# A change to a kernel

A Trainium2 kernel in raw Bass. Each change is traced through the code before it is run; then its result is given, and at the end why.

## The inputs

From the reference program:

~~~python
kernel_name = 'mk_cond_resid_d4_seqx_r4_1e3813'
~~~

The reference program's inputs, by name, type and shape:

~~~text
x: float32 [16, 256, 256]
cond_1024: float32 [16, 256]
L0_cond_Wx: float32 [256, 256]
L0_cond_Wh: float32 [256, 256]
L0_cond_b: float32 [256]
L1_cond_Wx: float32 [256, 1024]
L1_cond_Wh: float32 [256, 1024]
L1_cond_b: float32 [1024]
L2_cond_gate_w: float32 [768, 4]
L2_cond_gate_b: float32 [4]
L2_cond_time_w: float32 [256, 8]
L2_cond_time_b: float32 [8]
L2_cond_ew1: float32 [4, 256, 1024]
L2_cond_eb1: float32 [4, 1024]
L2_cond_ew2: float32 [4, 1024, 256]
L2_cond_eb2: float32 [4, 256]
L2_cond_sw1: float32 [256, 1024]
L2_cond_sb1: float32 [1024]
L2_cond_sw2: float32 [1024, 256]
L2_cond_sb2: float32 [256]
L3_cond_base_up: float32 [256, 256]
L3_cond_base_down: float32 [256, 256]
L3_cond_ln_gamma: float32 [256]
L3_cond_ln_beta: float32 [256]
L3_cond_W1: float32 [256, 256]
L3_cond_bias1: float32 [256]
L3_cond_W2: float32 [256, 8192]
L3_cond_bias2: float32 [8192]
~~~

## The kernel

This version passes the check below. Parts that the changes do not touch are left out, as marked.

~~~python
from contextlib import ExitStack
import concourse.bass as bass
from concourse import mybir
F32 = mybir.dt.float32
F16 = mybir.dt.float16
I32 = mybir.dt.int32
ALU = mybir.AluOpType
ACT = mybir.ActivationFunctionType
AX_X = mybir.AxisListType.X
P = 128
B, T, D = 16, 256, 256
C = D // P
U = 16
NB = T // U
G = 8
E = 4
SHARED = E
F = 1024
M = F // P
R = 8
K3 = 3 * R
Q = 4
HI, LO = 0, 1
S_RNN = 64.0
S_LSTM = 64.0
S_W1 = 256.0
S_W2 = 256.0
S_AD = 64.0
S_LOW = 8.0
HEAD, WRIST = T // 3, 2 * (T // 3)
SEGMENTS = [(0, HEAD), (HEAD, WRIST), (WRIST, T)]
FO_TILES = [2, 3, 4, 5]
IG_TILES = [0, 1, 6, 7]
def build_program(nc, a, out, scratch):
    ctx = ExitStack()
    with ctx:
        def sb(name, shape, dt):
            return ctx.enter_context(nc.sbuf_tensor(name, shape, dt))
        def sem(name):
# ... lines 40 to 54 stand in the diff
        id64 = sb("id64", [P, P], F16)
        XR = seq[:, 10240:11264].rearrange("p (h c t b) -> p h c t b", h=2, c=C, t=U)
# ... lines 57 to 104 left out
        st = sb("st", [B, 4], F32)
        lnwb = GH[0:B].rearrange("b i h n -> b (i h n)").bitcast(F32)
        gamma, beta = lnwb[:, 0:D], lnwb[:, D:2 * D]
        lnT = sb("lnT", [P, C, B], F32)
# ... lines 109 to 141 stand in the diff
            pe_fo pe_ig a_fo a_ig v_fc v_ig v_c2 v_cell a_tc v_hh v_h2 v_hl v_x2
            pe_h a_g v_gh v_gl pe_d pe_y v_y
            pe_mod v_seg v_oh v_wm v_idx v_ln a_ln v_route v_own p_b1 p_bias pe_w2 v_low pe_row a_row v_row
            pe_ad v_ad v_x3 pe_e0 pe_e1 v_e0 v_e1 a_e0 a_e1 v_w0 v_w1 a_x3 p_x3
# ... lines 146 to 179 stand in the diff
            for b in range(3):
# ... lines 181 to 186 left out
        @block.sync
# ... lines 188 to 227 stand in the diff
                sp.dma_start(out[bass.ds(b, 1), :, :].rearrange("o (k p) d -> p (o k) d", p=P),
                             y4[:, slot]).then_inc(s[f"st_out{slot}"], 16)
            def step(b, slot, prev, this, next1, next2):
                if next2:
                    sp.wait_ge(s["pe_e1"], b + 1)
# ... lines 233 to 241 left out
        def _(pool):
# ... lines 243 to 310 left out
            def x3_lo(b, slot):
                pool.wait_ge(s["a_x3"], b + 1)
                x = X[:, :, bass.ds(b, 1), :].rearrange("p c o t -> p c (o t)")
                TT(X3[:, slot, LO], x, X3[:, slot, HI], ALU.subtract).then_inc(s["p_x3"], 1)
            x3_lo(0, 0)
            adapter_steps(pool, step)
# ... lines 317 to 337 stand in the diff
                for dst, src in small:
# ... lines 339 to 369 stand in the diff
                act.wait_ge(s["pe_r"], n + 1)
# ... lines 371 to 373 left out
                nc.scalar.activation(RH[:, r % 2, HI], z, ACT.Tanh, scale=1 / S_RNN).then_inc(s["a_rh"], 1)
# ... lines 375 to 383 left out
            def lstm_cell(blk, u):
                n = blk * U + u
                act.wait_ge(s["v_c2"], n + 1)
                nc.scalar.activation(tc[:], c2[:], ACT.Tanh, scale=0.5).then_inc(s["a_tc"], 1)
            def gelu(tile, m, scale, bias, banks):
                act.wait_ge(s["pe_h"], tile + 1)
# ... lines 390 to 398 stand in the diff
                        rnn_step(it + 1, u)
                    lstm_cell(it, u)
                    if not first:
# ... lines 402 to 409 stand in the diff
                gelu(NB * M + m, m, 1 / S_W1, sb1[:, m:m + 1], HB)
                if m == 1:
# ... lines 412 to 421 stand in the diff
                    j = n % (2 * M)
# ... lines 423 to 463 left out
        def _(dve):
# ... lines 465 to 479 left out
            dve.wait_ge(s["ld_cond"], 16)
# ... lines 481 to 484 left out
            link(V.reduce_sum(st[:, 2:3], sq[:, :], AX_X))
# ... lines 486 to 492 stand in the diff
            V.tensor_copy(condT[:].rearrange("p c b -> p (c b)"), bank[4][:, 0:C * B]).then_inc(s["v_cond"], 1)
            dve.wait_ge(s["pe_cond"], 2)
            V.tensor_copy(lnT[:].rearrange("p c b -> p (c b)"), bank[4][:, C * B:2 * C * B]).then_inc(s["v_cond"], 1)
            dve.wait_ge(s["v_cond"], 2)
            flat = condT[:].rearrange("p c b -> p (c b)")
# ... lines 498 to 502 left out
            V.tensor_tensor(lasth(LH, LO), cond2[:], lasth(LH, HI), ALU.subtract).then_inc(s["v_cond"], 1)
            dve.wait_ge(s["ld_bias"], 64)
            dve.wait_ge(s["v_const"], 3)
            for lo, hi_, scale in ((0, 3 * D, S_LSTM), (3 * D, 4 * D, 2 * S_LSTM), (4 * D, 5 * D, S_RNN)):
                link(V.tensor_scalar(bias_hi[:, lo:hi_], bias_rows[:, lo:hi_], scale, None, ALU.mult))
                link(V.tensor_copy(bias_pad[0:1, lo:hi_], bias_hi[0:1, lo:hi_]))
# ... lines 509 to 527 stand in the diff
                c, part_ = piece % C, piece // C
                src = X[:, c, :, bass.ds(blk * U, U)]
                dst = [XR[:, h, c].rearrange("p t b -> p b t") for h in (HI, LO)]
                if part_ == 0:
                    V.tensor_copy(dst[HI], src).then_inc(s["v_xr"], 1)
                else:
                    dve.wait_ge(s["v_xr"], blk * 4 + 2)
                    V.tensor_tensor(dst[LO], src, dst[HI], ALU.subtract).then_inc(s["v_xr"], 1)
# ... lines 536 to 558 left out
            def lstm_step(blk, u):
# ... lines 560 to 578 left out
                V.scalar_tensor_tensor(hh, to, 1.0, tc[:], ALU.add, ALU.mult).then_inc(s["v_hh"], 1)
                if not isinstance(n, int) or n > 0:
                    dve.wait_ge(s["v_x2"], n)
                V.scalar_tensor_tensor(h2[:], to, 1.0, tc[:], ALU.add, ALU.mult).then_inc(s["v_h2"], 1)
                dve.wait_ge(s["v_h2"], n + 1)
                dve.wait_ge(s["v_hh"], n + 1)
# ... lines 585 to 597 stand in the diff
            def cut_sums(h):
                if h == HI:
                    dve.wait_ge(s["v_x2p"], 2 * (NB - 1))
# ... lines 601 to 614 left out
            def means2():
# ... lines 616 to 619 left out
                V.tensor_scalar(silu[:], silu[:], 0.25, None, ALU.mult).then_inc(s["v_seg"], 1)
            def modulation():
                dve.wait_ge(s["pe_mod"], 1)
                bias = time_b[:, :].rearrange("p (j o) -> p j o", o=1).to_broadcast([P, 2 * E, B])
                link(V.tensor_tensor(mod[:], zg[:, E:3 * E], bias, ALU.add))
                link(V.tensor_scalar(mod[:, 0:E], mod[:, 0:E], 1.0, None, ALU.add))
# ... lines 626 to 632 stand in the diff
                        extras[u]()
                    if not first:
                        if u == 0:
                            for k in range(3):
                                split_x2(it - 1, k)
# ... lines 638 to 643 stand in the diff
                        split_x(it + 2, (u - 3) // 2)
# ... lines 645 to 651 stand in the diff
            dve.wait_ge(s["v_x2"], T)
            for k in (2, 0, 1):
                split_x2(NB - 1, k)
            dve.wait_ge(s["v_sum"], NB)
# ... lines 656 to 717 left out
            for k in range(2):
# ... lines 719 to 735 stand in the diff
            V.tensor_scalar(down, down, S_AD, None, ALU.mult).then_inc(s["v_ad"], 1)
            def routed_split(i, n):
                split_g((NB + 1) * M + i * (4 * M) + n, n)
            def routed_out(b, k, seg):
                lo, hi_ = SEGMENTS[seg]
# ... lines 741 to 797 left out
        def _(pe):
# ... lines 799 to 809 left out
            last.then_inc(s["pe_cond"], 1)
            pe.wait_ge(s["v_ln"], 2)
            pe.wait_ge(s["v_cond"], 1)
            for c in range(C):
                last = nc.tensor.transpose(bank[4][:, (C + c) * B:(C + c + 1) * B], ln[:, c * P:(c + 1) * P],
# ... lines 815 to 836 stand in the diff
                    z = RB[:, m * 256:(m + 1) * 256]
# ... lines 838 to 890 left out
            def hidden(tile, w, x, bank_, free):
                free()
                for c in range(C):
                    last = three(bank_[:, 0:256], lambda h: w(h, c), lambda h: x(h, c), c == 0, c == C - 1)
                last.then_inc(s["pe_h"], 1)
            def down_(tile, j, w, first, last_, ybank):
                pe.wait_ge(s["v_gl"], tile + 1)
                for c in range(C):
                    last = three(ybank[:, c * 256:(c + 1) * 256], lambda h: w(h, c),
                                 lambda h: GH[:, j % 4, h], first and c == 0, last_)
                last.then_inc(s["pe_d"], 1)
            def shared_hidden(blk, m):
                tile = blk * M + (M + m)
                def free():
# ... lines 905 to 930 stand in the diff
                for e in range(2 * E):
                    for c in range(C):
                        last = MM(bank[4][:, (E + e) * B:(E + e + 1) * B], time_w[:, c, e:e + 1].to_broadcast([P, P]),
                                  silu[:, c * B:(c + 1) * B], start=(e == 0 and c == 0), stop=(c == C - 1),
                                  skip_group_check=True)
                last.then_inc(s["pe_mod"], 1)
            def logits():
                pe.wait_ge(s["v_gate"], 1)
                for e in range(E):
                    for f in range(6):
                        rhs = gate_in[:, f // 2, (f % 2) * B:(f % 2 + 1) * B]
# ... lines 942 to 957 stand in the diff
                    if not last:
                        rnn_step(it + 1, u)
                    elif u == 12:
                        modulation()
                    if u < 8:
                        if u == 0:
                            pe.wait_ge(s["p_x1l"], it * U + U)
                        lstm_x(1, u)
                    elif not last:
                        if u == 8:
                            pe.wait_ge(s["p_x1l"], it * U + (U + G))
                        lstm_x(0, u - 8)
                    if not first:
                        for kind, m in FILL[u]:
                            if kind == "h":
# ... lines 973 to 982 stand in the diff
            block_steps(NB - 1, False, True, False)
            for j in range(M + 2):
                if j < M:
                    shared_hidden(NB - 1, j)
                if j == 0:
# ... lines 988 to 1000 stand in the diff
                for kk in range(C):
                    last = nc.tensor.transpose(bank[5][:, l * 256 + kk * P:l * 256 + (kk + 1) * P],
# ... lines 1003 to 1018 stand in the diff
                k, m = j // M, j % M
# ... lines 1020 to 1026 stand in the diff
                experts = [[expert_of(b, k) for k in range(2)] for b in batches]
# ... lines 1028 to 1091 left out
_order += [("d", M - 2), ("d", M - 1)]
# ... lines 1093 to 1099 stand in the diff
def kernel(**inputs):
# ... lines 1101 to 1105 left out
    for name, value in inputs.items():
        v = _np.ascontiguousarray(value)
# ... lines 1108 to 1114 stand in the diff
~~~

## The check

Each version is built for the chip and then run in the instruction-level simulator with its race detector on. The run must end, and the outputs must be finite and agree with the reference within bounds. A version can fail by a data race, a semaphore race, a deadlock, NaN or inf, wrong values, a read of memory that it has not written, or a refusal by the build. The simulator fills memory that was never written with NaN and refuses most reads of bytes that still belong to an earlier tile.

## Change 1, to the kernel above

~~~diff
--- before.py
+++ after.py
@@ -40,15 +40,19 @@
             return ctx.enter_context(nc.semaphore(name))
         X = sb("X", [P, C, B, T], F32)
         XHL = sb("XHL", [P, 2, C, B, T], F16)
-        WE1 = sb("WE1", [P, E + 1, 2, C, F], F16)
-        WE2 = sb("WE2", [P, E + 1, 2, M, D], F16)
+        WE = sb("WE", [P, 2 * (E + 1), 2, C * F], F16)
+        SW1 = WE[:, 2 * SHARED].rearrange("p h (c f) -> p h c f", c=C)
+        SW2 = WE[:, 2 * SHARED + 1].rearrange("p h (m d) -> p h m d", m=M)
         seq = sb("seq", [P, 12288], F16)
         LW = seq[:, 0:8192].rearrange("p (h w c n) -> p h w c n", h=2, w=2, c=C)
         RW = seq[:, 8192:10240].rearrange("p (h w c n) -> p h w c n", h=2, w=2, c=C)
         stage = [sb(f"stage{i}", [P, 2048], F32) for i in range(2)]
-        brow = WE2[0:64, E - 1].rearrange("p h m d -> p (h m d)")
+        brow = WE[0:64, 2 * SHARED].rearrange("p h n -> p (h n)")
         bias_rows = brow[:, 0:2 * 5 * D].bitcast(F32)
         bias_hi = brow[:, 10 * D:15 * D]
+        before_sw2 = WE[:, 2 * SHARED + 1].rearrange("p h n -> p (h n)").bitcast(F32)
+        rnn_raw = before_sw2[:, 0:2 * C * D].rearrange("p (w c n) -> p w c n", w=2, c=C)
+        AW1 = before_sw2[:, 2 * C * D:3 * C * D].rearrange("p (c n) -> p c n", c=C)
         bias_pad = sb("bias_pad", [P, 5 * D], F16)
         ones_pad = sb("ones_pad", [P, 256], F16)
         idf = sb("idf", [P, P], F32)
@@ -109,33 +113,35 @@
         bias1 = sb("bias1", [P, C], F32)
         hidT = sb("hidT", [P, C, B], F32)
         bias2 = sb("bias2", [P, Q * C, R], F32)
-        AW1 = WE1[:, E - 1, HI].rearrange("p c f -> p (c f)")[:, 0:2 * C * D].bitcast(F32).rearrange(
-            "p (c n) -> p c n", c=C)
         bank = [ctx.enter_context(nc.psum_tensor(f"bank{i}", [P, 512], F32)) for i in range(8)]
         FO, IG = bank[0:2], bank[2:4]
         RB, HB, YB = bank[4], bank[5:7], bank[7]
         mid_bank = [bank[0:2], bank[6:8]]
-        xin = XHL[:].rearrange("p h c b t -> p (h c b t)").bitcast(F32).rearrange("p (n d) -> p n d", d=D)
-        dead = seq[:, 0:8192].bitcast(F32)
-        w2_stage = [seq[:, 4096 * i:4096 * (i + 1)].bitcast(F32).rearrange("p (k n) -> p k n", k=C) for i in range(3)]
+        xhl_flat = XHL[:].rearrange("p h c b t -> p (h c b t)")
+        xin = xhl_flat.bitcast(F32).rearrange("p (s b d) -> p s b d", s=2, b=B)
+        w2_in = [WE[:, g].rearrange("p h n -> p (h n)").bitcast(F32).rearrange("p (c n) -> p c n", c=C)
+                 for g in range(Q * C)]
+        lowT = xhl_flat[:, 2048:4096].bitcast(F32).rearrange("p (g b r) -> p g b r", g=Q * C, b=B)
+        rows = [[XHL[:, h, k, 0:4, P:2 * P] for k in range(2)] for h in (HI, LO)]
+        dead = stage[0]
         down, up, upT = [dead[:, i * C * D:(i + 1) * C * D].rearrange("p (c n) -> p c n", c=C) for i in range(3)]
-        lowT = stage[0][:, 0:Q * D].rearrange("p (g b r) -> p g b r", g=Q * C, b=B)
-        rows = stage[1][:, 0:Q * D].bitcast(F16).rearrange("p (h q d) -> p h q d", h=2, q=Q)
         spare = stage[1][:, Q * D:]
         before = spare[:, 0:256].rearrange("p (j e b) -> p j e b", j=E, e=E)
         wprod = spare[:, 256:640].rearrange("p (k e s b) -> p k e s b", k=2, e=E, s=3)
         tmp_bm = spare[:, 640:896].rearrange("p (k b m) -> p k b m", k=2, b=B)
         tmp_y = spare[:, 896:992].rearrange("p (c n) -> p c n", c=C)
-        low = [stage[0][0:K3, Q * D + 512 * i:Q * D + 512 * (i + 1)].bitcast(F16) for i in range(2)]
-        adead = WE1[:].rearrange("p e h c f -> p (e h c f)")
+        low = [stage[1][0:K3, 512 * i:512 * (i + 1)].bitcast(F16) for i in range(2)]
+        adead = WE[:].rearrange("p j h n -> p (j h n)")
         weff = adead[:, 0:4096].rearrange("p (s q h c n) -> p s q h c n", s=2, q=2, h=2, c=C)
         X3 = adead[:, 4096:6144].rearrange("p (s h c t) -> p s h c t", s=2, h=2, c=C)
         MH = adead[:, 6144:8192].rearrange("p (s h c t) -> p s h c t", s=2, h=2, c=C)
-        fdead = WE2[:].rearrange("p e h m d -> p (e h m d)").bitcast(F32)
+        fdead = adead[:, 8192:16384].bitcast(F32)
         weff_f = fdead[:, 0:2048].rearrange("p (s q c n) -> p s q c n", s=2, q=2, c=C)
         mid = fdead[:, 2048:3072].rearrange("p (s c t) -> p s c t", s=2, c=C)
         y4 = fdead[:, 3072:4096].rearrange("p (s k d) -> p s k d", s=2, k=2)
-        names = """ld_stage0 ld_stage1 ld_x ld_small ld_cond ld_bias ld_w2_0 ld_w2_1 ld_w2_2 ld_updown ld_low0 ld_low1 st_scratch st_out0 st_out1
+        names = """ld_stage0 ld_stage1 ld_small ld_first ld_cond ld_bias ld_rnn
+            ld_x0 ld_x1 ld_x2 ld_x3 ld_x4 ld_x5 ld_x6 ld_x7
+            ld_w2_0 ld_w2_1 ld_w2_2 ld_w2_3 ld_w2_4 ld_w2_5 ld_w2_6 ld_w2_7 ld_updown ld_low0 ld_low1 st_scratch st_out0 st_out1
             a_whi v_wlo g_const v_const pe_x a_x v_x
             pe_cond v_cond a_cond v_gate pe_gate a_gate v_xr v_x2p v_sum
             pe_rx pe_r a_rh  p_rlo p_x1 p_x1h p_x1l
@@ -146,34 +152,30 @@
             pe_id pe_mid a_mid v_mid pe_out a_out""".split()
         s = {n: sem(n) for n in names}
         block = ctx.enter_context(nc.Block())
-        def weight_jobs():
-            wide = lambda x: x.rearrange("(c p) n -> p c n", p=P)
-            jobs = []
-            jobs.append(([(lambda st: st[:, 0:512].rearrange("p (c n) -> p c n", c=C), wide(a["L0_cond_Wx"])),
-                          (lambda st: st[:, 512:1024].rearrange("p (c n) -> p c n", c=C), wide(a["L0_cond_Wh"]))],
-                         [(lambda st: st[:, 0:1024], S_RNN,
-                           *[RW[:, h].rearrange("p w c n -> p (w c n)") for h in (HI, LO)])]))
-            for w, name, scale in ((0, "L1_cond_Wx", S_LSTM), (1, "L1_cond_Wh", S_LSTM / 2)):
-                four = lambda st: st[:, :].rearrange("p (c n) -> p c n", c=C)
-                jobs.append(([(four, wide(a[name]))],
-                             [(lambda st: st[:, :].rearrange("p (c n) -> p c n", c=C)[:, :, 0:3 * D], scale,
-                               *[LW[:, h, w, :, 0:3 * D] for h in (HI, LO)]),
-                              (lambda st: st[:, :].rearrange("p (c n) -> p c n", c=C)[:, :, 3 * D:], 2 * scale,
-                               *[LW[:, h, w, :, 3 * D:] for h in (HI, LO)])]))
-            for e in [SHARED, *range(E)]:
-                w1 = a["L2_cond_sw1"] if e == SHARED else a["L2_cond_ew1"][e]
-                w2 = a["L2_cond_sw2"] if e == SHARED else a["L2_cond_ew2"][e]
-                jobs.append(([(lambda st: st[:, :].rearrange("p (c n) -> p c n", c=C), wide(w1))],
-                             [(lambda st: st[:, :], S_W1,
-                               *[WE1[:, e, h].rearrange("p c n -> p (c n)") for h in (HI, LO)])]))
-                jobs.append(([(lambda st: st[:, :].rearrange("p (m n) -> p m n", m=M), wide(w2))],
-                             [(lambda st: st[:, :], S_W2,
-                               *[WE2[:, e, h].rearrange("p m n -> p (m n)") for h in (HI, LO)])]))
-            return jobs
-        JOBS = weight_jobs()
-        pieces_after = [sum(len(j[1]) for j in JOBS[:n + 1]) for n in range(len(JOBS))]
-        def loads_after(n):
-            return 16 * sum(len(JOBS[i][0]) for i in range(n % 2, n + 1, 2))
+        PIECE = 256
+        N_RNN, N_LSTM, N_MATRIX = 1, 16, 8
+        LSTM_SPLIT = N_RNN + N_LSTM
+        SHARED_SPLIT = LSTM_SPLIT + 2 * N_MATRIX
+        ALL_SPLIT = SHARED_SPLIT + 2 * E * N_MATRIX
+        def rnn_piece():
+            flat = lambda t: t.rearrange("p w c n -> p (w c n)")
+            return flat(rnn_raw), S_RNN, flat(RW[:, HI]), flat(RW[:, LO])
+        def lstm_piece(i):
+            w, c, gate = i // 8, i // 4 % 2, i % 4
+            scale = (S_LSTM, S_LSTM / 2)[w] * (2 if gate == 3 else 1)
+            at = slice(gate * D, (gate + 1) * D)
+            return (stage[w][:, (i % 8) * PIECE:(i % 8 + 1) * PIECE], scale, LW[:, HI, w, c, at], LW[:, LO, w, c, at])
+        def shared_piece(i):
+            w, at = i // N_MATRIX, slice(i % N_MATRIX * PIECE, (i % N_MATRIX + 1) * PIECE)
+            j = 2 * SHARED + w
+            return stage[w][:, at], (S_W1, S_W2)[w], WE[:, j, HI, at], WE[:, j, LO, at]
+        def expert_piece(j, i):
+            at = slice(i * PIECE, (i + 1) * PIECE)
+            part_ = lambda h: WE[:, bass.ds(j, 1), h, at].rearrange("p o n -> p (o n)")
+            return stage[0][:, at], S_W1, part_(HI), part_(LO)
+        EXPERT_WINDOWS = (3, 5, 7, 9, 11, 13, 14, 15)
+        def x_tiles(half, i):
+            return X[:, i % C, 4 * (i // C):4 * (i // C) + 4, half * P:(half + 1) * P]
         def in_slot(b, slot):
             return b * 8 + (16 - 8 * slot)
         def adapter_steps(engine, step):
@@ -188,40 +190,54 @@
         def _(sp):
             with nc.allow_non_contiguous_dma(reason="small tables, once"):
                 sp.dma_start(cond[:, :], a["cond_1024"]).then_inc(s["ld_cond"], 16)
-                for n, (loads, _) in enumerate(JOBS):
-                    if n >= 2:
-                        sp.wait_ge(s["v_wlo"], pieces_after[n - 2])
-                    for view, src in loads:
-                        sp.dma_start(view(stage[n % 2]), src).then_inc(s[f"ld_stage{n % 2}"], 16)
-                    if n == 0:
-                        sp.wait_ge(s["g_const"], 3)
-                        for row in (0, 32):
-                            sp.dma_start(bias_rows[row:row + 1, 0:4 * D],
-                                         a["L1_cond_b"].rearrange("(a n) -> a n", a=1)).then_inc(s["ld_bias"], 16)
-                            sp.dma_start(bias_rows[row:row + 1, 4 * D:5 * D],
-                                         a["L0_cond_b"].rearrange("(a n) -> a n", a=1)).then_inc(s["ld_bias"], 16)
-                w2 = a["L3_cond_W2"].rearrange("(k p) n -> p k n", p=P)
+                wide = lambda w: w.rearrange("(c p) n -> p c n", p=P)
+                def load_x(half, quarter):
+                    some = slice(4 * quarter, 4 * quarter + 4)
+                    sp.dma_start(xin[:, half, some, :], a["x"][some, half * P:(half + 1) * P, :].rearrange("b t d -> t b d")
+                                 ).then_inc(s[f"ld_x{half * 4 + quarter}"], 16)
+                for quarter in range(4):
+                    load_x(0, quarter)
+                for w, name in enumerate(("L0_cond_Wx", "L0_cond_Wh")):
+                    sp.dma_start(rnn_raw[:, w], wide(a[name])).then_inc(s["ld_rnn"], 16)
+                sp.wait_ge(s["g_const"], 3)
+                for row in (0, 32):
+                    sp.dma_start(bias_rows[row:row + 1, 0:4 * D],
+                                 a["L1_cond_b"].rearrange("(a n) -> a n", a=1)).then_inc(s["ld_bias"], 16)
+                    sp.dma_start(bias_rows[row:row + 1, 4 * D:5 * D],
+                                 a["L0_cond_b"].rearrange("(a n) -> a n", a=1)).then_inc(s["ld_bias"], 16)
+                for w, name in enumerate(("L1_cond_Wx", "L1_cond_Wh")):
+                    sp.dma_start(stage[w][:, :].rearrange("p (c n) -> p c n", c=C), wide(a[name])
+                                 ).then_inc(s[f"ld_stage{w}"], 16)
+                for quarter in range(4):
+                    load_x(1, quarter)
                 for g in range(Q * C):
-                    if g == 0:
-                        sp.wait_ge(s["pe_ig"], T)
-                        sp.wait_ge(s["v_hl"], T)
-                    if g >= 3:
-                        sp.wait_ge(s["pe_w2"], g - 2)
-                    sp.dma_start(w2_stage[g % 3], w2[:, :, g * 1024:(g + 1) * 1024]).then_inc(s[f"ld_w2_{g % 3}"], 16)
-                sp.wait_ge(s["pe_w2"], Q * C)
+                    sp.dma_start(w2_in[g], wide(a["L3_cond_W2"])[:, :, g * 1024:(g + 1) * 1024]
+                                 ).then_inc(s[f"ld_w2_{g}"], 16)
+                sp.wait_ge(s["v_wlo"], N_RNN + N_LSTM // 2)
+                sp.dma_start(stage[0][:, :].rearrange("p (c n) -> p c n", c=C), wide(a["L2_cond_sw1"])
+                             ).then_inc(s["ld_stage0"], 16)
+                sp.wait_ge(s["v_wlo"], LSTM_SPLIT)
+                sp.dma_start(stage[1][:, :].rearrange("p (m n) -> p m n", m=M), wide(a["L2_cond_sw2"])
+                             ).then_inc(s["ld_stage1"], 16)
+                for j in range(2 * E):
+                    sp.wait_ge(s["v_wlo"], SHARED_SPLIT + (j - 1) * N_MATRIX if j else LSTM_SPLIT + N_MATRIX)
+                    src = a[("L2_cond_ew1", "L2_cond_ew2")[j % 2]][j // 2]
+                    sp.dma_start(stage[0][:, :].rearrange("p (c n) -> p c n", c=(C, M)[j % 2]), wide(src)
+                                 ).then_inc(s["ld_stage0"], 16)
+                    if j == 0:
+                        sp.wait_ge(s["a_row"], 2)
+                        sp.wait_ge(s["v_row"], 2)
+                        for q in range(Q):
+                            for place, h in enumerate((HI, LO, HI) if q in LEFT else (HI, HI, LO)):
+                                row = rows[h][q // 2][:, q % 2 * 2:q % 2 * 2 + 2, :]
+                                dst = scratch[place, :, q, :].rearrange("n (i d) -> n i d", i=2)
+                                sp.dma_start(dst, row).then_inc(s["st_scratch"], 16)
+                sp.wait_ge(s["v_wlo"], ALL_SPLIT)
                 for dst, name in ((down, "L3_cond_base_down"), (up, "L3_cond_base_up")):
-                    sp.dma_start(dst, a[name].rearrange("(c p) n -> p c n", p=P)).then_inc(s["ld_updown"], 16)
-                sp.wait_ge(s["a_row"], 2)
-                sp.wait_ge(s["v_row"], 2)
-                n_scratch = 0
-                for q in range(Q):
-                    for place, h in enumerate((HI, LO, HI) if q in LEFT else (HI, HI, LO)):
-                        for_b = scratch[:, place * R:(place + 1) * R, q, :]
-                        sp.dma_start(for_b, rows[:, h, q, :]).then_inc(s["st_scratch"], 16)
-                        n_scratch += 1
-                sp.wait_ge(s["st_scratch"], 16 * n_scratch)
+                    sp.dma_start(dst, wide(a[name])).then_inc(s["ld_updown"], 16)
+                sp.wait_ge(s["st_scratch"], N_SCRATCH)
             def load_low(b, slot):
-                sp.dma_start(low[slot], scratch[bass.ds(b, 1), :, :, :].rearrange("o r q d -> (o r) (q d)")
+                sp.dma_start(low[slot], scratch[:, bass.ds(b * R, R), :, :].rearrange("h r q d -> h r (q d)")
                              ).then_inc(s[f"ld_low{slot}"], 16)
             def store_out(b, slot):
                 sp.wait_ge(s["a_out"], b * 2 + 2)
@@ -317,21 +333,20 @@
         @block.scalar
         def _(act):
             act.sem_inc(s["a_g"], M)
-            for b in range(B):
-                act.dma_start(xin[8 * b:8 * b + 8, :, :], a["x"][b].rearrange("(n t) d -> t n d", t=8)
-                              ).then_inc(s["ld_x"], 16)
             with nc.allow_non_contiguous_dma(reason="small tables, once"):
                 cols = lambda name, k: a[name].rearrange("(m p) -> p m", p=P)
+                for dst, src in ((gamma[:, :], a["L3_cond_ln_gamma"].partition_broadcast(B)),
+                                 (beta[:, :], a["L3_cond_ln_beta"].partition_broadcast(B)),
+                                 (bias1[:, :], cols("L3_cond_bias1", C)),
+                                 (AW1[:, :, :], a["L3_cond_W1"].rearrange("(c p) n -> p c n", p=P))):
+                    act.dma_start(dst, src).then_inc(s["ld_first"], 16)
                 small = [(sb1[:, :], cols("L2_cond_sb1", M)), (sb2[:, :], cols("L2_cond_sb2", C)),
-                         (bias1[:, :], cols("L3_cond_bias1", C)),
                          (gate_w[:, :, :], a["L2_cond_gate_w"].rearrange("(f p) e -> p f e", p=P)),
                          (time_w[:, :, :], a["L2_cond_time_w"].rearrange("(c p) e -> p c e", p=P)),
                          (gate_b[:, :], a["L2_cond_gate_b"].partition_broadcast(P)),
                          (time_b[:, :], a["L2_cond_time_b"].partition_broadcast(P)),
                          (bias2[:, :, :], a["L3_cond_bias2"].rearrange("(g p r) -> p g r", p=P, r=R)),
-                         (gamma[:, :], a["L3_cond_ln_gamma"].partition_broadcast(B)),
-                         (beta[:, :], a["L3_cond_ln_beta"].partition_broadcast(B)),
-                         (AW1[:, :, :], a["L3_cond_W1"].rearrange("(c p) n -> p c n", p=P))]
+                         ]
                 small += [(eb1[:, e, :], a["L2_cond_eb1"][e].rearrange("(m p) -> p m", p=P)) for e in range(E)]
                 small += [(eb2[:, e, :], a["L2_cond_eb2"][e].rearrange("(m p) -> p m", p=P)) for e in range(E)]
                 assert len(small) == N_SMALL
@@ -339,31 +354,27 @@
                     act.dma_start(dst, src).then_inc(s["ld_small"], 16)
             act.wait_ge(s["v_ln"], 1)
             nc.scalar.activation(st[:, 1:2], st[:, 3:4], ACT.Sqrt).then_inc(s["a_ln"], 1)
-            done = 0
-            for n, (_, pieces) in enumerate(JOBS):
-                act.wait_ge(s[f"ld_stage{n % 2}"], loads_after(n))
-                for view, scale, hi, _lo in pieces:
-                    if n == len(JOBS) - 2:
-                        act.wait_ge(s["pe_cond"], 3)
-                    if n == len(JOBS) - 1:
-                        act.wait_ge(s["v_const"], 4)
-                    nc.scalar.activation(hi, view(stage[n % 2]), ACT.Copy, scale=scale).then_inc(s["a_whi"], 1)
-                if n == 2:
-                    for j in range(NB):
-                        act.wait_ge(s["pe_x"], j + 1)
-                        src = bank[2 + j % 2][:, 0:256].rearrange("p (n b t) -> p b n t", n=2, b=B)
-                        nc.scalar.activation(X[:, 1, :, j * 16:(j + 1) * 16].rearrange("p b (n t) -> p b n t", n=2),
-                                             src, ACT.Copy).then_inc(s["a_x"], 1)
             for m in range(C):
                 if m == 0:
                     act.wait_ge(s["pe_cond"], 3)
-                    act.wait_ge(s["ld_small"], 16 * N_SMALL)
+                    act.wait_ge(s["ld_first"], 16 * N_FIRST)
                 nc.scalar.activation(hidT[:, m, :], bank[4][:, 64 + m * B:64 + (m + 1) * B], ACT.Gelu,
                                      bias=bias1[:, m:m + 1]).then_inc(s["a_cond"], 1)
             act.wait_ge(s["v_cond"], 1)
             nc.scalar.preload_act_table_set(GELU_TANH_SET)
             nc.scalar.activation(tcond[:, :], condT[:, :, :].rearrange("p c b -> p (c b)"), ACT.Tanh, scale=0.5
                                  ).then_inc(s["a_cond"], 1)
+            def weight_hi(piece):
+                view, scale, hi, _lo = piece
+                nc.scalar.activation(hi, view, ACT.Copy, scale=scale).then_inc(s["a_whi"], 1)
+            def x_first_half(i):
+                act.wait_ge(s["pe_x"], i + 1)
+                nc.scalar.activation(x_tiles(0, i), bank[i % 4][:, :].rearrange("p (b t) -> p b t", b=4), ACT.Copy
+                                     ).then_inc(s["a_x"], 1)
+            for i in range(0, 8, 2):
+                x_first_half(i)
+            act.wait_ge(s["ld_rnn"], 32)
+            weight_hi(rnn_piece())
             def rnn_step(blk, r):
                 n = blk * U + r
                 z = RB[:, :].rearrange("p (m t b) -> p m t b", m=C, t=U)[:, :, r, :]
@@ -390,9 +401,15 @@
                 act.wait_ge(s["v_gl"], tile - 1)
                 nc.scalar.activation(gel[:, m % 2, :], banks[m % len(banks)][:, 0:256], ACT.Gelu_apprx_tanh,
                                      scale=scale, bias=bias).then_inc(s["a_g"], 1)
+            piece = 0
             for r in range(U):
                 rnn_step(0, r)
-            def block_steps(it, first, last):
+                for _ in range(LSTM_PIECES[r]):
+                    if piece % 8 == 0:
+                        act.wait_ge(s[f"ld_stage{piece // 8}"], 16)
+                    weight_hi(lstm_piece(piece))
+                    piece += 1
+            def block_steps(it, first, last, matrix=False):
                 for u in range(U):
                     lstm_gates(it, u)
                     if not last:
@@ -402,8 +419,29 @@
                         for kind, m in FILL[u]:
                             if kind == "h":
                                 gelu(it * M + m, m, 1 / S_W1, sb1[:, m:m + 1], HB)
+                    if first:
+                        if u % N_MATRIX == 0:
+                            act.wait_ge(s[f"ld_stage{u // N_MATRIX}"], 32)
+                        if u == 0:
+                            act.wait_ge(s["v_const"], 4)
+                        weight_hi(shared_piece(u))
+                        if u in ROW_WINDOWS:
+                            row_hi(ROW_WINDOWS.index(u))
+                    if matrix and u in EXPERT_WINDOWS:
+                        i = EXPERT_WINDOWS.index(u)
+                        if i == 0:
+                            act.wait_ge(s["ld_stage0"], it * 16 + 32)
+                        weight_hi(expert_piece(it - 1, i))
+            def row_hi(k):
+                act.wait_ge(s["pe_row"], k + 1)
+                if k == 0:
+                    act.wait_ge(s["pe_x"], 16)
+                nc.scalar.activation(rows[HI][k], bank[(7, 5)[k]][:, :].rearrange("p (i d) -> p i d", i=4),
+                                     ACT.Copy, scale=S_LOW).then_inc(s["a_row"], 1)
             block_steps(0, True, False)
-            with act.Fori(1, NB - 1) as it:
+            with act.Fori(1, 2 * E + 1) as it:
+                block_steps(it, False, False, matrix=True)
+            with act.Fori(2 * E + 1, NB - 1) as it:
                 block_steps(it, False, False)
             block_steps(NB - 1, False, True)
             for m in range(M):
@@ -412,10 +450,6 @@
                     act.wait_ge(s["v_gate"], 2)
                     nc.scalar.activation(pr[:], lg[:], ACT.Exp).then_inc(s["a_gate"], 1)
                     nc.scalar.preload_act_table_set(GELU_TANH_SET)
-            for k in range(2):
-                act.wait_ge(s["pe_row"], k + 1)
-                nc.scalar.activation(rows[:, HI, 2 * k:2 * k + 2, :].rearrange("p q d -> p (q d)"), bank[2 + k][:, :],
-                                     ACT.Copy, scale=S_LOW).then_inc(s["a_row"], 1)
             act.wait_ge(s["p_b1"], 2 * E - 1)
             with act.Fori(0, B // 2) as i:
                 for n in range(4 * M):
@@ -486,7 +520,7 @@
             V.tensor_scalar(st[:, 3:4], st[:, 2:3], 1.0 / D, 1e-5, ALU.mult, ALU.add).then_inc(s["v_ln"], 1)
             dve.wait_ge(s["a_ln"], 1)
             link(V.reciprocal(st[:, 0:1], st[:, 1:2]))
-            dve.wait_ge(s["ld_small"], 16 * N_SMALL)
+            dve.wait_ge(s["ld_first"], 16 * N_FIRST)
             link(V.scalar_tensor_tensor(ln[:, :], ln[:, :], st[:, 0:1], gamma[:, :], ALU.mult, ALU.mult))
             V.tensor_tensor(ln[:, :], ln[:, :], beta[:, :], ALU.add).then_inc(s["v_ln"], 1)
             dve.wait_ge(s["pe_cond"], 1)
@@ -509,19 +543,17 @@
                 link(V.scalar_tensor_tensor(bias_pad[32:33, lo:hi_], bias_rows[32:33, lo:hi_], scale,
                                             bias_hi[32:33, lo:hi_], ALU.mult, ALU.subtract))
             V.drain().then_inc(s["v_const"], 1)
-            hi_n = 0
-            for n, (_, pieces) in enumerate(JOBS):
-                for view, scale, hi, lo in pieces:
-                    hi_n += 1
-                    dve.wait_ge(s["a_whi"], hi_n)
-                    V.scalar_tensor_tensor(lo, view(stage[n % 2]), scale, hi, ALU.mult, ALU.subtract
-                                           ).then_inc(s["v_wlo"], 1)
-                if n == 2:
-                    for j in range(NB):
-                        dve.wait_ge(s["pe_x"], j + 1)
-                        src = bank[j % 2][:, 0:256].rearrange("p (n b t) -> p b n t", n=2, b=B)
-                        V.tensor_copy(X[:, 0, :, j * 16:(j + 1) * 16].rearrange("p b (n t) -> p b n t", n=2),
-                                      src).then_inc(s["v_x"], 1)
+            def weight_lo(n, piece):
+                view, scale, hi, lo = piece
+                dve.wait_ge(s["a_whi"], n + 1)
+                V.scalar_tensor_tensor(lo, view, scale, hi, ALU.mult, ALU.subtract).then_inc(s["v_wlo"], 1)
+            def x_out(half, i):
+                dve.wait_ge(s["pe_x"], half * 8 + i + 1)
+                V.tensor_copy(x_tiles(half, i), bank[i % 4][:, :].rearrange("p (b t) -> p b t", b=4)
+                              ).then_inc(s["v_x"], 1)
+            for i in range(1, 8, 2):
+                x_out(0, i)
+            weight_lo(0, rnn_piece())
             xcb = X[:].rearrange("p c b t -> p (c b) t")
             xhl = XHL[:].rearrange("p h c b t -> p h (c b) t")
             def split_x(blk, piece):
@@ -585,13 +617,21 @@
                 V.tensor_tensor(hl, h2[:], hh, ALU.subtract).then_inc(s["v_hl"], 1)
                 dve.wait_ge(s["p_x1"], n * 2 + 2)
                 V.scalar_tensor_tensor(x, h2[:], 0.5, x, ALU.mult, ALU.add).then_inc(s["v_x2"], 1)
-            dve.wait_ge(s["a_x"], NB)
-            dve.wait_ge(s["v_x"], NB)
+            dve.wait_ge(s["a_x"], 4)
+            dve.wait_ge(s["v_x"], 4)
             for k in range(4):
                 split_x(0, k)
-            dve.wait_ge(s["pe_rx"], 1)
-            for k in range(4):
-                split_x(1, k)
+            piece = 0
+            for r in range(U):
+                for _ in range(LSTM_PIECES[r]):
+                    weight_lo(N_RNN + piece, lstm_piece(piece))
+                    piece += 1
+                if r in X_STEPS:
+                    x_out(1, r - X_STEPS[0])
+                if r == 1:
+                    dve.wait_ge(s["pe_rx"], 1)
+                if r in (1, 2, 3, 4):
+                    split_x(1, r - 1)
             cut = [HEAD // U, WRIST // U]
             spans = [(cut[0] * U, HEAD), (HEAD, cut[0] * U + U), (cut[1] * U, WRIST), (WRIST, cut[1] * U + U)]
             counts = [T, T - (WRIST - HEAD), T - HEAD]
@@ -626,7 +666,26 @@
             zg = bank[4][:, 0:12 * B].rearrange("p (j b) -> p j b", b=B)
             extras = {3: lambda: cut_sums(HI), 5: lambda: cut_sums(LO), 7: seg_sums, 8: seg_sums2, 9: means,
                       10: means2, 13: modulation}
-            def block_steps(it, first, last, xr):
+            def add_bias(g):
+                z = bank[5 + g // 4][:, (g % 4) * P:(g % 4 + 1) * P].rearrange("p (r b) -> p r b", r=R)
+                bias = bias2[:, g, :].rearrange("p (r o) -> p r o", o=1).to_broadcast([P, R, B])
+                V.tensor_tensor(lowT[:, g].rearrange("p b r -> p r b"), z, bias, ALU.add).then_inc(s["v_low"], 1)
+            def row_lo(k):
+                dve.wait_ge(s["a_row"], k + 1)
+                V.scalar_tensor_tensor(rows[LO][k], bank[(7, 5)[k]][:, :].rearrange("p (i d) -> p i d", i=4),
+                                       S_LOW, rows[HI][k], ALU.mult, ALU.subtract).then_inc(s["v_row"], 1)
+            def first_block(u):
+                for k in range(2):
+                    if u in BIAS_WINDOWS[k]:
+                        i = BIAS_WINDOWS[k].index(u)
+                        if i == 0:
+                            dve.wait_ge(s["pe_w2"], 4 * (k + 1))
+                            dve.wait_ge(s["ld_small"], 16 * N_SMALL)
+                        add_bias(4 * k + 2 * i)
+                        add_bias(4 * k + 2 * i + 1)
+                if u in ROW_WINDOWS:
+                    row_lo(ROW_WINDOWS.index(u))
+            def block_steps(it, first, last, xr, matrix=False):
                 for u in range(U):
                     lstm_step(it, u)
                     if last and u in extras:
@@ -638,6 +697,12 @@
                         for kind, m in FILL[u]:
                             if kind == "h":
                                 split_g(it * M + m, m)
+                    if first:
+                        weight_lo(LSTM_SPLIT + u, shared_piece(u))
+                        first_block(u)
+                    if matrix and u in EXPERT_WINDOWS:
+                        i = EXPERT_WINDOWS.index(u)
+                        weight_lo((it - 1) * N_MATRIX + (SHARED_SPLIT + i), expert_piece(it - 1, i))
                     if xr and u in (3, 5, 7, 9):
                         if u == 3:
                             dve.wait_ge(s["pe_rx"], it + 2)
@@ -645,7 +710,10 @@
                 if not first:
                     add_y(it - 1)
             block_steps(0, True, False, True)
-            with dve.Fori(1, NB - 2) as it:
+            with dve.Fori(1, 2 * E + 1) as it:
+                block_steps(it, False, False, True, matrix=True)
+            dve.wait_ge(s["st_scratch"], N_SCRATCH)
+            with dve.Fori(2 * E + 1, NB - 2) as it:
                 block_steps(it, False, False, True)
             block_steps(NB - 2, False, False, False)
             block_steps(NB - 1, False, True, False)
@@ -719,17 +787,6 @@
                 free(V.reduce_sum(wslot[:, k], wprod[:, k].rearrange("p e s b -> p s b e"), AX_X))
             dve.wait_ge(s["v_own"], own[0])
             add_y(NB - 1)
-            for g in range(Q * C):
-                if g % 4 == 0:
-                    dve.wait_ge(s["pe_w2"], g + 4)
-                z = bank[g // 4][:, (g % 4) * P:(g % 4 + 1) * P].rearrange("p (r b) -> p r b", r=R)
-                bias = bias2[:, g, :].rearrange("p (r o) -> p r o", o=1).to_broadcast([P, R, B])
-                V.tensor_tensor(lowT[:, g].rearrange("p b r -> p r b"), z, bias, ALU.add).then_inc(s["v_low"], 1)
-            for k in range(2):
-                dve.wait_ge(s["a_row"], k + 1)
-                V.scalar_tensor_tensor(rows[:, LO, 2 * k:2 * k + 2, :].rearrange("p q d -> p (q d)"), bank[2 + k][:, :],
-                                       S_LOW, rows[:, HI, 2 * k:2 * k + 2, :].rearrange("p q d -> p (q d)"),
-                                       ALU.mult, ALU.subtract).then_inc(s["v_row"], 1)
             dve.wait_ge(s["pe_ad"], 1)
             V.tensor_scalar(upT[:].rearrange("p c n -> p (c n)"), bank[5][:, :], S_AD, None, ALU.mult
                             ).then_inc(s["v_ad"], 1)
@@ -815,22 +872,28 @@
                                            idf[0:B, 0:B])
             last.then_inc(s["pe_cond"], 1)
             pe.wait_ge(s["v_cond"], 2)
-            pe.wait_ge(s["ld_small"], 16 * N_SMALL)
+            pe.wait_ge(s["ld_first"], 16 * N_FIRST)
             for m in range(C):
                 for c in range(C):
                     last = MM(bank[4][:, 64 + m * B:64 + (m + 1) * B], AW1[:, c, m * P:(m + 1) * P], lnT[:, c, :],
                               start=(m == 0 and c == 0), stop=(c == C - 1), skip_group_check=True)
             last.then_inc(s["pe_cond"], 1)
-            pe.wait_ge(s["ld_x"], 16 * B)
-            for j in range(NB):
-                if j >= 2:
-                    pe.wait_ge(s["a_x"], j - 1)
-                    pe.wait_ge(s["v_x"], j - 1)
-                for c in range(C):
-                    for n in range(2):
-                        last = nc.tensor.transpose(bank[2 * c + j % 2][:, n * P:(n + 1) * P],
-                                                   xin[:, 2 * j + n, c * P:(c + 1) * P], idf[:])
+            def transpose_x(half, i):
+                if i % C == 0:
+                    pe.wait_ge(s[f"ld_x{half * 4 + i // C}"], 16)
+                if half == 0 and i >= 4:
+                    pe.wait_ge(s["v_x" if i % 2 else "a_x"], (i - 4) // 2 + 1)
+                elif half == 1 and i < 4:
+                    pe.wait_ge(s["v_x"], 4)
+                    pe.wait_ge(s["a_x"], 4)
+                elif half == 1:
+                    pe.wait_ge(s["v_x"], 4 + i - 3)
+                for k in range(4):
+                    last = nc.tensor.transpose(bank[i % 4][:, k * P:(k + 1) * P],
+                                               xin[:, half, 4 * (i // C) + k, (i % C) * P:(i % C + 1) * P], idf[:])
                 last.then_inc(s["pe_x"], 1)
+            for i in range(8):
+                transpose_x(0, i)
             def rnn_x(blk):
                 pe.wait_ge(s["v_xr"], blk * 4 + 4)
                 for m in range(C):
@@ -905,26 +968,49 @@
                     if m == 0:
                         pe.wait_ge(s["v_x2p"], blk * 2 + 2)
                     pe.wait_ge(s["a_g"], tile - 1)
-                hidden(tile, lambda h, c: WE1[:, SHARED, h, c, m * P:(m + 1) * P],
+                hidden(tile, lambda h, c: SW1[:, h, c, m * P:(m + 1) * P],
                        lambda h, c: XHL[:, h, c, :, bass.ds(blk * U, U)], HB[m % 2], free)
             def shared_down(blk, m):
                 if m == 0:
                     pe.wait_ge(s["v_y"], blk + 1)
-                down_(blk * M + (M + m), m, lambda h, c: WE2[:, SHARED, h, m, c * P:(c + 1) * P],
+                down_(blk * M + (M + m), m, lambda h, c: SW2[:, h, m, c * P:(c + 1) * P],
                       m == 0, m == M - 1, YB)
-            pe.wait_ge(s["v_wlo"], pieces_after[2])
+            def low_rank(n):
+                g = n // 2
+                if n % 2 == 0:
+                    pe.wait_ge(s[f"ld_w2_{g}"], 16)
+                for r in range(n % 2 * 4, n % 2 * 4 + 4):
+                    z = bank[5 + g // 4][:, (g % 4) * P + r * B:(g % 4) * P + (r + 1) * B]
+                    for c in range(C):
+                        last = MM(z, w2_in[g][:, c, r:8 * P:R], hidT[:, c, :], start=(g % 4 == r == c == 0),
+                                  stop=(c == C - 1), skip_group_check=True)
+                if n % 2 == 1:
+                    last.then_inc(s["pe_w2"], 1)
+            def transpose_low(k):
+                pe.wait_ge(s["v_low"], 4 * (k + 1))
+                for g in range(4 * k, 4 * k + 4):
+                    last = nc.tensor.transpose(bank[(7, 5)[k]][:, (g % 4) * P:(g % 4 + 1) * P],
+                                               lowT[:, g].rearrange("p b r -> p (b r)"), idf[:])
+                last.then_inc(s["pe_row"], 1)
+            pe.wait_ge(s["v_wlo"], N_RNN)
             pe.wait_ge(s["v_const"], 4)
             pe.wait_ge(s["v_cond"], 3)
             pe.wait_ge(s["a_cond"], 2)
             rnn_x(0)
+            low_piece = iter(range(2 * Q * C))
             for r in range(U):
                 rnn_step(0, r)
+                if r in X_STEPS:
+                    transpose_x(1, r - X_STEPS[0])
+                elif r > X_STEPS[-1]:
+                    low_rank(next(low_piece))
             pe.wait_ge(s["a_rh"], U)
             rnn_x(1)
             pe.wait_ge(s["p_x1l"], U)
+            pe.wait_ge(s["v_wlo"], LSTM_SPLIT)
+            pe.wait_ge(s["v_x"], 12)
             for i in range(8):
                 lstm_x(0, i)
-            pe.wait_ge(s["v_wlo"], pieces_after[4])
             def modulation():
                 pe.wait_ge(s["v_seg"], 1)
                 pe.wait_ge(s["a_rh"], T)
@@ -942,16 +1028,6 @@
                         last = MM(bank[4][:, e * B:(e + 1) * B], gate_w[:, f, e:e + 1].to_broadcast([P, P]), rhs,
                                   start=False, stop=(f == 5), skip_group_check=True)
                 last.then_inc(s["pe_gate"], 1)
-            def low_rank(g):
-                pe.wait_ge(s[f"ld_w2_{g % 3}"], 16 * (g // 3 + 1))
-                if g == 0:
-                    pe.wait_ge(s["a_ig"], T)
-                for r in range(R):
-                    z = bank[g // 4][:, (g % 4) * P + r * B:(g % 4) * P + (r + 1) * B]
-                    for c in range(C):
-                        last = MM(z, w2_stage[g % 3][:, c, r:8 * P:R], hidT[:, c, :], start=(g % 4 == r == c == 0),
-                                  stop=(c == C - 1), skip_group_check=True)
-                last.then_inc(s["pe_w2"], 1)
             def block_steps(it, first, last, rx):
                 for u in range(U):
                     lstm_step(it, u)
@@ -973,10 +1049,18 @@
                                 shared_hidden(it - 1, m)
                             else:
                                 shared_down(it - 1, m)
+                    if first:
+                        for n in low_piece:
+                            low_rank(n)
+                            break
+                        if u in TRANSPOSE_WINDOWS:
+                            transpose_low(TRANSPOSE_WINDOWS.index(u))
                 if rx:
                     pe.wait_ge(s["a_rh"], it * U + 2 * U)
                     rnn_x(it + 2)
             block_steps(0, True, False, True)
+            pe.wait_ge(s["v_wlo"], SHARED_SPLIT)
+            pe.wait_ge(s["v_row"], 2)
             with pe.Fori(1, NB - 2) as it:
                 block_steps(it, False, False, True)
             block_steps(NB - 2, False, False, False)
@@ -988,13 +1072,6 @@
                     logits()
                 if j >= 2:
                     shared_down(NB - 1, j - 2)
-                    low_rank(j - 2)
-            for g in range(Q * C):
-                pe.wait_ge(s["v_low"], g + 1)
-                last = nc.tensor.transpose(bank[2 + g // 4][:, (g % 4) * P:(g % 4 + 1) * P],
-                                           lowT[:, g].rearrange("p b r -> p (b r)"), idf[:])
-                if g % 4 == 3:
-                    last.then_inc(s["pe_row"], 1)
             pe.wait_ge(s["ld_updown"], 32)
             pe.wait_ge(s["a_g"], (NB + 1) * M)
             for l in range(C):
@@ -1003,16 +1080,14 @@
                                                up[:, kk, l * P:(l + 1) * P], idf[:])
             last.then_inc(s["pe_ad"], 1)
             pe.wait_ge(s["v_idx"], 1)
-            pe.wait_ge(s["v_wlo"], pieces_after[-1])
-            pe.wait_ge(s["v_row"], 2)
-            w1 = WE1[:].rearrange("p e h c f -> p (e h c f)")
-            w2 = WE2[:].rearrange("p e h m d -> p (e h m d)")
+            pe.wait_ge(s["v_wlo"], ALL_SPLIT)
+            we = WE[:].rearrange("p j h n -> p (j h n)")
             def expert_of(b, k):
                 return pe.value_load(idx[0:1, k, bass.ds(b, 1)], min_val=0, max_val=E - 1)
             def routed_hidden(b, j, expert):
                 m = j % M
                 tile = (NB + 1) * M + b * (2 * M) + j
-                hidden(tile, lambda h, c: w1[:, bass.ds(expert * (2 * C * F) + ((h * C + c) * F + m * P), P)],
+                hidden(tile, lambda h, c: we[:, bass.ds(expert * (4 * C * F) + ((h * C + c) * F + m * P), P)],
                        lambda h, c: XHL[:, h, c, bass.ds(b, 1), :].rearrange("p o t -> p (o t)"),
                        bank[j % 4], lambda: pe.wait_ge(s["a_g"], tile - 3))
             def routed_down(b, j, expert):
@@ -1020,7 +1095,7 @@
                 if m == 0:
                     pe.wait_ge(s["v_x3"], b * 6 + 3 + 3 * k)
                 down_((NB + 1) * M + b * (2 * M) + j, j,
-                      lambda h, c: w2[:, bass.ds(expert * (2 * M * D) + ((h * M + m) * D + c * P), P)],
+                      lambda h, c: we[:, bass.ds(expert * (4 * M * D) + (((2 + h) * M + m) * D + c * P), P)],
                       m == 0, m == M - 1, [YB, bank[6]][k])
             def routed_pair(i, last):
                 batches = [i * 2, i * 2 + 1]
@@ -1093,7 +1168,13 @@
 FILL = [[] for _ in range(U)]
 for _n, _job in enumerate(_order):
     FILL[min(_n + 1, U - 1)].append(_job)
-N_SMALL = 19
+N_SCRATCH = 16 * Q * 3
+N_FIRST, N_SMALL = 4, 15
+LSTM_PIECES = [0, 0, 2, 2] + [1] * 12
+X_STEPS = list(range(4, 12))
+BIAS_WINDOWS = ((5, 6), (12, 13))
+TRANSPOSE_WINDOWS = (7, 14)
+ROW_WINDOWS = (8, 15)
 LEFT = (1, 2)
 GELU_TANH_SET = "gelu_apprx_tanh_and_others"
 GELU_SET = "gelu_and_others"
@@ -1108,7 +1189,7 @@
         arrays[f"in_{name}"] = v
         aps[name] = nc.dram_tensor(f"in_{name}", v.shape, mybir.dt.from_np(v.dtype), kind="ExternalInput").ap()
     out = nc.dram_tensor("out", (B, T, D), F32, kind="ExternalOutput").ap()
-    scratch = nc.dram_tensor("scratch", (B, K3, Q, D), F16, kind="Internal").ap()
+    scratch = nc.dram_tensor("scratch", (3, B * R, Q, D), F16, kind="Internal").ap()
     build_program(nc, aps, out, scratch)
     r = _run(nc, [arrays], core_ids=[0])
     return r.results[0]["out"]
~~~

### Trace

1. The diff, hunk by hunk.
 - Buffers: `WE1` and `WE2` merge into `WE` (10 matrix slots of 2x2048 F16). `brow` moves to slot 8, `rnn_raw` and `AW1` to slot 9, `w2_in[g]` to slots 0-7.
 - Views: `xin` is split by halves, `lowT` and `rows` lie in `XHL`, `dead` becomes `stage[0]`, and `low`, `adead`, `fdead` move. New semaphores are `ld_x0..7`, `ld_w2_0..7`, `ld_first`, `ld_rnn`.
 - Pieces: `JOBS` gives way to `rnn_piece`, `lstm_piece`, `shared_piece`, `expert_piece`, with counts 1, 17, 33, 97.
 - SP: new load order and waits on `v_wlo`; scratch stores move after the first expert load.
 - ACT: `ld_first`, even x tiles, pieces spread over RNN steps, block 0 and blocks 1-8, `row_hi`.
 - DVE: odd x tiles, all of the second half, `weight_lo`, `add_bias`, `row_lo`, and a wait on `st_scratch`.
 - PE: `transpose_x`, `low_rank` in halves, `transpose_low`, `SW1`/`SW2`, `we` offsets.
 - Constants, and the `scratch` shape.

2. x transposes. Tile i uses `bank[i % 4]`. In half 0, i=4 waits `a_x` 1 (tile 0 copied), i=5 `v_x` 1, i=7 `v_x` 2. In half 1, i=0 waits `v_x` 4 and `a_x` 4; i=4 waits `v_x` 4+4-3=5, reached when DVE copies tile 0 of that half; i=7 waits 8. `lstm_x(0, i)` then waits `v_x` 12, which covers 4+8 copies. Banks 0-3 are free before the LSTM writes them.

3. Does PE hang on DVE in the RNN phase? At r=8 PE wants `v_x` 5, produced at DVE r=4 after five LSTM pieces. Their ACT halves come by ACT r=4, which needs PE no further than step 4. No cycle. `LSTM_PIECES` sums to 2+2+12=16, matching `N_LSTM`.

4. Low rank. Sixteen halves: r=12..15 give four, block 0 u=0..11 give twelve. g=3 ends at u=3 and g=7 at u=11. DVE waits `pe_w2` 4 at u=5 and 8 at u=12. PE transposes at u=7 and u=14 after `v_low` 4 and 8, into banks 7 and 5. Bank 5 was last read by `add_bias(0..3)`, counted in `v_low`. PE waits `v_row` 2 before blocks that use HB and YB. No bank is shared without a wait.

5. `XHL` reuse. `lowT` is F16 columns 2048-4095 (HI, c=0, b=8..15); `rows` HI is b=0..3, t=128..255, starting at 0 and 4096. They are disjoint. ACT waits `pe_x` 16 before `rows[HI]`, and DVE has passed the `pe_x` wait for tile 15. `split_x2` at block it writes times of block it-1, so t>=128 begins at it=9, and `dve.wait_ge(s["st_scratch"], N_SCRATCH)` stands just before `Fori(2 * E + 1, ...)`. `N_SCRATCH` = 16*4*3 = 192 equals 12 stores of 16. This closes.

6. Slot 8 and 9 overwrites. Slot 8 held the bias rows; ACT waits `v_const` 4 at u=0. Slot 9 held `rnn_raw` and `AW1`; ACT reaches it at u=8 after `ld_stage1` 32, whose load waits `v_wlo` 17, past the RNN piece, and ACT has itself waited `pe_cond` 3. Slots 0-7 (`w2_in`) are overwritten from block 1, after ACT's `pe_row` 2 wait, which follows every `low_rank` matmul. Closed.

7. `stage[0]` reuse. Loads: LSTM Wx raises `ld_stage0` to 16, `sw1` to 32, expert matrix j to 48+16j. `sw1` waits `v_wlo` 9 = 1+8, the right count. Expert j=0 waits `LSTM_SPLIT + N_MATRIX` = 25, right, since shared pieces 0-7 read `stage[0]`.

8. Are experts j>=1 held off until matrix j-1 is split? The line is `sp.wait_ge(s["v_wlo"], SHARED_SPLIT + (j - 1) * N_MATRIX if j else LSTM_SPLIT + N_MATRIX)`. For j=1 that is 33+0 = 33. Expert matrix 0 is split in block it=1 with `weight_lo((it - 1) * N_MATRIX + (SHARED_SPLIT + i), expert_piece(it - 1, i))`, n=33..40, bringing `v_wlo` to 41 only at the end of u=15. So 33 says just that the shared matrices are done, which happens at block 0, u=15. For j=2 the wait is 41, where 49 marks matrix 1 finished; for j=7 it is 81, where 89 marks matrix 6 finished. Every trip is one matrix early.

9. Does another line close it? Between j=0 and j=1, SP waits `a_row` 2 and `v_row` 2; both are signalled in block 0's u=15 window. `st_scratch` is not waited there. SP never waits `ld_stage0`. So at the start of block 1 SP issues `L2_cond_ew2[0]` into all of `stage[0]`, while ACT begins at u=3 to read `stage[0][:, at]` for matrix 0 and DVE follows, up to u=15. ACT's `ld_stage0` wait of it*16+32 = 48 is a lower bound and does not hold the second DMA back.

10. The two loads j=0 and j=1 also write the same bytes with no completion wait between them. The Trainium skill's DMA page says that two DMAs on one queue are not ordered in completion and that only the completion semaphore orders them. The ACT and DVE reads of matrix 0 are unordered with the j=1 write in any case. The shared count on `ld_stage0` makes the 48 wait ambiguous too, as a second effect, and matrix 0 would receive the contents of matrix 1.

11. Remaining places. `we` offsets: expert*8192 with W2 at h+2 gives slot 2e+1, matching 2 matrices of 4096. The `ALL_SPLIT` wait of 97 = 33+64 guards `down`/`up` properly. `low` reads `scratch[:, b*R..]` as 24 rows, matching K3.

12. Forecast: the early overwrite of `stage[0]` at j=1 is present on every schedule and comes first, as a DMA write against unordered accesses of the same SBUF bytes. Ambiguous semaphore counts and wrong expert weights rank behind it. A data race is expected.

Verdict before the run: it fails with a data race (chance of passing: 4 in 100).

### Result

The version failed with a data race.

~~~text
RaceCondition: Single-core race (core 0)
WRITE(stage0) without proper synchronization with prior op WRITE(stage0) that updates ld_stage0 to 48, but this WRITE only waited on ld_stage0 >= 32. Both are SDMA packets (numbered per (queue, engine) ring, over the whole run, in the order their producers registered them): prior is packets on HWDGE queue of SP (qSPDynamicHW) engines 0,1,2,3,4,5,6,7,8,9,10,11,12,13,14,15 (#27 on engine 0); current is packets on HWDGE queue of SP (qSPDynamicHW) engines 0,1,2,3,4,5,6,7,8,9,10,11,12,13,14,15 (#40 on engine 0): same ring (engine 0), but no packet from #27 up to (not including) #40 carries DMB or W [cut]
Prior Instruction I-83 :  SP DMACopy wait:S[v_wlo]>=25 out=[dt.float32@stage0_set:[[2048, 128], [1024, 2], [1, 1024]]] in=[dt.float32@in_L2_cond_ew1_set:[[1024, 128], [131072, 2], [1, 1024]]] queue=qSPDynamicHW mode=Copy oob_is_err=True cce_op=AluOpType.bypass single_packet=False ant_dge_precooked=True  update:S[ld_stage0]+=16
Current Instruction I-99 :  SP DMACopy wait:S[v_wlo]>=33 out=[dt.float32@stage0_set:[[2048, 128], [256, 8], [1, 256]]] in=[dt.float32@in_L2_cond_ew2_set:[[256, 128], [32768, 8], [1, 256]]] queue=qSPDynamicHW mode=Copy oob_is_err=True cce_op=AluOpType.bypass single_packet=False ant_dge_precooked=True  update:S[ld_stage0]+=16
~~~

## Trying a fix

Step 8 found it. Prior I-83 is expert load j=0, which waits `v_wlo` 25 and brings `ld_stage0` to 48; current I-99 is j=1, which waits only 33 instead of 41. The offset `(j - 1)` must be `j`.

~~~diff
--- before.py
+++ after.py
@@ -221,5 +221,5 @@
                              ).then_inc(s["ld_stage1"], 16)
                 for j in range(2 * E):
-                    sp.wait_ge(s["v_wlo"], SHARED_SPLIT + (j - 1) * N_MATRIX if j else LSTM_SPLIT + N_MATRIX)
+                    sp.wait_ge(s["v_wlo"], SHARED_SPLIT + j * N_MATRIX if j else LSTM_SPLIT + N_MATRIX)
                     src = a[("L2_cond_ew1", "L2_cond_ew2")[j % 2]][j // 2]
                     sp.dma_start(stage[0][:, :].rearrange("p (c n) -> p c n", c=(C, M)[j % 2]), wide(src)
~~~

Load j=1 now waits for 41 and j=7 for 89, the counts at which matrix j-1 is split. ACT awaited that matrix's load and DVE awaited `a_whi`, so the wait orders both the old reads and the old write. Matrix 1 is needed only in block 2, after 41, so no cycle arises. The other `v_wlo` waits of SP count correctly. The risk left is a fault hidden behind the early race. Chance of passing: 90 in 100.

The patched version passed the check.

The run confirms that the patched version passes with `SHARED_SPLIT + j * N_MATRIX`; it was not run on a chip. The patch cures the fault: each expert load after the first waits until the previous matrix is split. It adds no more order than a single `stage[0]` needs and keeps the rest of the change. The only overlap given up is the unsafe one.

## Why change 1 failed

The rule comes from the Trainium skill's DMA page: two DMAs through one engine and queue are not ordered in their writes, and only the full completion count orders them. Before the change, `sp.wait_ge(s["v_wlo"], pieces_after[n - 2])` held each load until the job that last used its stage buffer was split. A chip is exposed too: matrix 0 can be overwritten before or while it is split. No run shows the wrong values themselves.

The trace in hindsight. Step 8 decided it by its counts; step 9 ruled out another guard. Step 10 named the pair of writes that the message reports, while step 9 led with the reads of matrix 0, which the message does not name, and step 12 spoke only of unordered accesses.

Recounted: 41, 49 and 89 as finishing counts, 81 as the early wait for j=7, and 192 for `N_SCRATCH` all hold. Two details are wrong without touching the verdict. Step 1 counts `ld_w2_0` to `ld_w2_2` as new, but they existed before; only `ld_w2_3` to `ld_w2_7` are new. Step 5 has `rows` HI start at 0 and 4096, which are the bases of the two c blocks; with t from 128 the rows start at columns 128 and 4224, still disjoint from `lowT`.

Step 10's claim that matrix 0 would receive matrix 1's contents was not run; a mixture is possible. Step 3 leaned on partly unprinted RNN steps, and step 5 on the unprinted body of `split_x2`. The patched version, which differs from the failing one only in this wait, settles those doubts for the simulator.

To carry over. When a change streams successive matrices through one staging buffer behind a running piece counter, compute for each load the count at which the previous matrix's last piece has been read, and compare the first and last trips with the wait.
